# Three graph-convolution layers and one radially filtered message pass on a graph

A Trainium2 kernel in raw Bass, and a series of changes to it. Each change is traced through the code, then its result is given.

The kernel handles 12,500 nodes as 98 windows of 128 and 200,000 edges as 196 blocks of 1,024, four blocks to a round. In each pass GPSIMD gathers source rows from `table`, the vector engine builds one-hot matrices and, outside the fused first layer, splits or filters the rows, the tensor engine multiplies them into `ps_sum`, and the vector engine adds the result to `sumT`. The first layer also builds count matrices for the first 50 windows from 800 small sub-tables, whose first tile and number of extra tiles are loaded from `sub_table`, and multiplies them by the three-part features in `parts`. Between passes the scalar engine stages `sumT`, and the tensor and vector engines collect and project the node features. Counting semaphores order everything, many of them started one or two up so that two-deep buffers can run ahead.

## The inputs

The reference program's inputs, by name, type and shape:

~~~text
x: float32 [12500, 64]
src: int32 [200000]
dst: int32 [200000]
edge_attr_50: float32 [200000, 50]
L0_gnn_W1: float32 [64, 64]
L0_gnn_b1: float32 [64]
L0_gnn_W2: float32 [64, 64]
L0_gnn_b2: float32 [64]
L0_gnn_W3: float32 [64, 64]
L0_gnn_b3: float32 [64]
L1_gnn_W_pre: float32 [64, 64]
L1_gnn_b_pre: float32 [64]
L1_gnn_W_rad: float32 [64, 50]
L1_gnn_b_rad: float32 [64]
L1_gnn_W_post: float32 [64, 64]
L1_gnn_b_post: float32 [64]
~~~

## The kernel

This version passes the check below. Parts that the changes do not touch are left out, as marked.

~~~python
from contextlib import ExitStack, nullcontext
import concourse.bass as bass
import numpy as np
from concourse import mybir
F32 = mybir.dt.float32
BF16 = mybir.dt.bfloat16
F16 = mybir.dt.float16
F8 = mybir.dt.float8e4
I32 = mybir.dt.int32
ALU = mybir.AluOpType
ACT = mybir.ActivationFunctionType
AX = mybir.AxisListType
REDUCE = bass.bass_isa.ReduceOp
P = 128
NODES, EDGES, D, RADIAL = 12500, 200000, 64, 50
WINDOWS = -(-NODES // P)
LAST = NODES - (WINDOWS - 1) * P
PAD_NODES = WINDOWS * P
SPAN = 160
MORE = 128
SUMS = PAD_NODES + SPAN
BLOCK_TILES = 8
BLOCK = BLOCK_TILES * P
BLOCKS = -(-EDGES // BLOCK)
TILES = BLOCKS * BLOCK_TILES
SLOTS = 4
ROUNDS = BLOCKS // SLOTS
ROUND_TILES = SLOTS * BLOCK_TILES
GATHERED = 16 * BLOCK_TILES
GROUP = 7
GROUPS = WINDOWS // GROUP
HEAD = 50
HEAD_NODES = HEAD * P
PAIRS = HEAD // 2
SUB = 8
SETS = 4
STRIDE = 1024
TURNS = P // SUB
SUBS = HEAD * P // SUB
JOINT = SUB * WINDOWS
MAIN = 2
EXTRA = 1
UNIT = 16
GCN_LAYERS = 3
PASSES = GCN_LAYERS + 1
EPS = 1e-5
assert BLOCKS % SLOTS == 0 and SUB * WINDOWS <= STRIDE and (P // SUB) % SETS == 0 and WINDOWS % GROUP == 0 and GROUPS % 2 == 0 and HEAD % 2 == 0 and P // SUB // SETS == 4
def PROJECT(p):
    return 2 * p
def COLLECT(p):
    return 2 * p + 1
POST = 2 * GCN_LAYERS + 1
def gnn_program(nc, x, src, dst, radial, W1, b1, W2, b2, W3, b3, W_pre, b_pre, W_rad, b_rad, W_post, b_post, out):
    ctx = ExitStack()
    with ctx:
        def sbuf(name, shape, dt=F32):
            return ctx.enter_context(nc.sbuf_tensor(name, shape, dt))
        def sem(name):
            return ctx.enter_context(nc.semaphore(name))
        def cut(buffer, at, n):
            return buffer[:, at:at + n]
        table = nc.dram_tensor("table", (PAD_NODES, D), F32, kind="Internal").ap()
        table_pw = table.rearrange("(p w) f -> p w f", w=WINDOWS)
        counts = nc.dram_tensor("counts", (HEAD, P, WINDOWS * P // 4), F32, kind="Internal").ap()
# ... lines 65 to 165 left out
        B_PRE, B_POST = 3, 4
        ps = ctx.enter_context(nc.psum_tensor("ps", [P, 8, 512], F32))
# ... lines 168 to 227 left out
        dense_taken = sem("dense_taken")
        filter_ready = sem("filter_ready")
        msg_ready = sem("msg_ready")
        root_wanted = sem("root_wanted")
        root_ready = sem("root_ready")
        sums_done = sem("sums_done")
        h_ready = sem("h_ready")
        nf_staged = sem("nf_staged")
        flipped = sem("flipped")
        fn_staged = sem("fn_staged")
        z_ready = sem("z_ready")
        z_used = sem("z_used")
        table_written = sem("table_written")
        y_ready = sem("y_ready")
        exp_made = sem("exp_made")
        exp_ready = sem("exp_ready")
        out_ready = sem("out_ready")
        out_written = sem("out_written")
        N_LOADS = 4 + 5 + 5 + 2
        N_CONSTS = 10
        def groups(g, n=1):
            return bass.ds(g * GROUP, n * GROUP)
        def nodes(g):
            return bass.ds(g * (GROUP * P), GROUP * P)
        def over_features(column):
            return column.unsqueeze(2).to_broadcast((P, column.shape[1], D))
        def over_windows(row, n):
            return row.unsqueeze(1).to_broadcast((P, n, D))
        FUSED, REDO, LAST_PASS = -1, 0, GCN_LAYERS
# ... lines 257 to 282 left out
            def block(self, i, j):
                return self.round(i) * SLOTS + j
            def turn(self, i, j):
                return (i + self.before) * SLOTS + j
            def gathers(self, i):
                return (i + self.before) * GATHERED + GATHERED
        def earlier(pair):
            return nc.s_assert_within(pair - 1, 0, PAIRS - 2, skip_runtime_bounds_check_because="pair is over 0")
        def below(pair):
            return nc.s_assert_within(pair, 0, PAIRS - 1, skip_runtime_bounds_check_because="it is under pairs")
# ... lines 293 to 315 left out
        def _(sp):
# ... lines 317 to 371 left out
            with sp.Fori(0, GROUPS - 1) as g:
                sp.wait_ge(out_ready, g + 2)
                sp.dma_start(out[nodes(g), :].rearrange("(w p) f -> p w f", p=P),
                             node[:, groups(g), :]).then_inc(out_written, 16)
            sp.wait_ge(out_ready, GROUPS + 1)
            first = (GROUPS - 1) * GROUP
            sp.dma_start(out[first * P:(WINDOWS - 1) * P, :].rearrange("(w p) f -> p w f", p=P),
                         node[:, first:WINDOWS - 1, :]).then_inc(out_written, 16)
            sp.dma_start(out[(WINDOWS - 1) * P:NODES, :], node[0:LAST, WINDOWS - 1, :]).then_inc(out_written, 16)
            sp.wait_ge(out_written, 16 * (GROUPS + 1))
        @block.gpsimd
        def _(pool):
            nc.gpsimd.memset(xs[:, WINDOWS - 1, :], 0.0).then_inc(xs_cleared, 1)
            nc.gpsimd.memset(ident[:, :], 0.0).then_inc(consts_made, 1)
            nc.gpsimd.memset(one[:, :], 1.0).then_inc(consts_made, 1)
            nc.gpsimd.memset(found[:, :], 0.0).then_inc(consts_made, 1)
            nc.gpsimd.memset(sub_table[:, 2 * SUBS:], 0).then_inc(consts_made, 1)
            nc.gpsimd.iota(iota_i[:, 0:SPAN], pattern=[[1, SPAN]], base=0, channel_multiplier=0).then_inc(consts_made, 1)
            nc.gpsimd.iota(iota_i[:, SPAN:SPAN + WINDOWS], pattern=[[MORE, WINDOWS]], base=SPAN,
                           channel_multiplier=0).then_inc(consts_made, 1)
            nc.gpsimd.iota(iota_block, pattern=[[1, P], [0, BLOCK_TILES]], base=0, channel_multiplier=0,
                           allow_small_or_imprecise_dtypes=True).then_inc(consts_made, 1)
            nc.gpsimd.iota(sub_start[:, :], pattern=[[STRIDE, SUBS]], base=0, channel_multiplier=0,
                           allow_small_or_imprecise_dtypes=True).then_inc(consts_made, 1)
            nc.gpsimd.iota(block_no, pattern=[[1, BLOCKS]], base=0, channel_multiplier=0,
                           allow_small_or_imprecise_dtypes=True).then_inc(consts_made, 1)
            pool.wait_ge(consts_made, N_CONSTS - 1)
            nc.gpsimd.affine_select(out=ident[:, :], in_=ident[:, :], compare_op=ALU.not_equal, fill=1.0,
                                    base=0, pattern=[[-1, P]], channel_multiplier=1).then_inc(consts_made, 1)
            pool.wait_ge(block_range, 2)
            nc.gpsimd.partition_all_reduce(range_p1, range_p, P, REDUCE.max).then_inc(range_all, 1)
            pool.wait_ge(z_used, (PROJECT(0) + 1) * GROUPS + 2)
            nc.gpsimd.iota(iota_joint, pattern=[[1, JOINT]], base=0, channel_multiplier=0,
                           allow_small_or_imprecise_dtypes=True).then_inc(turns_made, 1)
            nc.gpsimd.iota(iota_main, pattern=[[1, P], [0, MAIN]], base=0, channel_multiplier=0,
                           allow_small_or_imprecise_dtypes=True).then_inc(turns_made, 1)
            def gather(at, i, j):
                pool.sem_inc(gather_turn, 1)
                for k in range(BLOCK_TILES):
                    c = j * BLOCK_TILES + k
                    nc.gpsimd.indirect_dma_start(
                        out=rows[:, j, k * D:(k + 1) * D], out_offset=None, in_=table[:, :],
                        in_offset=bass.IndirectOffsetOnAxis(ap=row_stage[:, c:c + 1], axis=0),
                    ).then_inc(gathered[j], 16)
            pool.wait_ge(table_written, 16 * GROUPS)
            pool.wait_ge(tail_known, 1)
            at = Pass(pool, FUSED)
            with pool.Fori(0, at.rounds) as i:
                for j in range(SLOTS):
                    pool.wait_ge(rows_staged, at.turn(i, j + 1))
                    pool.wait_ge(slot_free, at.turn(i, j + 1))
                    gather(at, i, j)
            pool.wait_ge(check_ready, 2)
            nc.gpsimd.partition_all_reduce(check[:, :], check_p[:, :], P, REDUCE.add).then_inc(check_all, 1)
            pool.wait_ge(mode_ready, 1)
            for p in range(PASSES):
                at = Pass(pool, p)
                pool.wait_ge(table_written, 16 * GROUPS * (p + 1))
                with pool.If(at.rounds > 0) if p == REDO else nullcontext():
                    with pool.Fori(0, at.rounds) as i:
                        for j in range(SLOTS):
                            pool.wait_ge(rows_staged, at.turn(i, j + 1))
                            gather(at, i, j)
                if p == GCN_LAYERS - 1:
                    pool.wait_ge(sums_done, GCN_LAYERS)
                    nc.gpsimd.memset(radial_sb[:, :, :], 1.0).then_inc(radial_ones, 1)
        @block.scalar
        def _(act):
            def square_root(n, to, of):
                act.wait_ge(root_wanted, n + 1)
                nc.scalar.activation(to, of, ACT.Sqrt).then_inc(root_ready, 1)
            def project(p):
                def features(g2, h):
                    act.wait_ge(h_ready, g2 * 2 + (p * GROUPS + h + 1))
                    nc.scalar.activation(stage_nf[:, h, :, :], node[:, groups(g2 * 2 + h), :], ACT.Relu).then_inc(nf_staged, 1)
                def transposed(g2, h):
                    act.wait_ge(flipped, g2 * 2 + (p * GROUPS + h + 1))
                    nc.scalar.copy(stage_fn[0:D, h, :], ps_t[h][0:D, 0:GROUP * P]).then_inc(fn_staged, 1)
                by_turns(act, features, transposed)
            def stage_sums(s, g2, h, rows):
                act.wait_ge(z_ready, g2 * 2 + (s * GROUPS + h - 1))
                nc.scalar.copy(stage_fn[0:rows, h, :], sumT[0:rows, nodes(g2 * 2 + h)]).then_inc(fn_staged, 1)
            act.sem_inc(sub_copied, 2)
            for h in range(2):
# ... lines 456 to 510 left out
            def closing_sums(g2, h):
                stage_sums(POST, g2, h, D)
# ... lines 513 to 520 left out
        def _(dve):
            steps = [0]
            def then(ins):
                ins.then_inc(step, 1)
                steps[0] += 1
            def settle():
                dve.wait_ge(step, steps[0])
# ... lines 528 to 549 left out
            def one_hot(to, columns, tile0, rel):
                for k in range(BLOCK_TILES):
                    one = nc.vector.tensor_scalar(to[:, k, :], columns, rel[:, bass.ds(tile0 + k, 1)], None,
                                                  ALU.is_equal)
                return one
            def tile_hots(to, columns, of):
                return nc.vector.tensor_tensor(to, columns, of.unsqueeze(1).to_broadcast(to.shape), ALU.is_equal)
            def split_rows(at, i, j):
                whole = rows[:, j, :].rearrange("p (k f) -> p k f", f=D)
                high, middle = split_upper[j % 2][:, :, 0:D], split_upper[j % 2][:, :, D:]
                def after(k):
                    dve.wait_ge(split_step, at.turn(i, j) * 3 + k)
                dve.wait_ge(gathered[j], at.gathers(i))
                nc.vector.tensor_copy(high, whole).then_inc(split_step, 1)
                dve.wait_ge(split_ready, at.turn(i, j + 1))
                after(1)
                nc.vector.tensor_tensor(rest, whole, high, ALU.subtract).then_inc(split_step, 1)
                after(2)
                nc.vector.tensor_copy(middle, rest).then_inc(split_step, 1)
                after(3)
                nc.vector.tensor_tensor(split_low[j % 2], rest, middle, ALU.subtract).then_inc(split_ready, 1)
            def add_sum(at, i, j, n):
                dve.wait_ge(summed, at.turn(i, j + 3))
                first = dve.value_load(base[0:1, bass.ds(at.block(i, j), 1)], min_val=0, max_val=NODES)
                to = sumT[0:n, bass.ds(first, SPAN)]
                dve.wait_ge(slot_free, at.turn(i, j + SLOTS))
                nc.vector.tensor_tensor(to, to, ps_sum[0:n, j % 2, 0:SPAN], ALU.add).then_inc(slot_free, 1)
            def add_more(at, i, j, sums):
                n = dve.value_load(more[0:1, bass.ds(at.block(i, j), 1)], min_val=0, max_val=WINDOWS)
                with dve.If(n > 0):
                    first = dve.value_load(base[0:1, bass.ds(at.block(i, j), 1)], min_val=0, max_val=NODES)
                    dve.wait_ge(slot_free, at.turn(i, j + SLOTS))
                    dve.sem_inc(dve_turn, 1)
                    with dve.Fori(0, n) as m:
                        nc.vector.tensor_scalar(rel_more[:, :], dst_rel[:, bass.ds(at.block(i, j) * BLOCK_TILES, BLOCK_TILES)],
                                                start[:, bass.ds(m, 1)], None, ALU.subtract).then_inc(more_rel, 1)
                        dve.wait_ge(more_rel, dve.snap(count))
                        one_hot(onehot_more, iota[:, 0:MORE], 0, rel_more).then_inc(more_ready, 1)
                        dve.wait_ge(more_summed, dve.snap(count))
                        start_at = nc.s_assert_within(
                            first + (m * MORE + SPAN), 0, NODES,
                            skip_runtime_bounds_check_because="it is at most the largest destination")
                        to = sumT[0:D, bass.ds(start_at, MORE)]
                        nc.vector.tensor_tensor(to, to, sums[0:D, :], ALU.add).then_inc(more_added, 1)
                        dve.wait_ge(more_added, dve.snap(count))
                        dve.reg_add(count, count, 1)
            def take_dense(p, i, h):
                dve.wait_ge(dense_ready, i * 2 + (p * HEAD + h + 3))
                nc.vector.tensor_reduce(dense_sum[:, h, :], ps_dense[:, h, :].rearrange("p (c f) -> p f c", c=3),
                                        AX.X, ALU.add).then_inc(dense_summed, 1)
                dve.wait_ge(dense_summed, i * 2 + (p * HEAD + h + 3))
                mine = node[:, bass.ds(i * 2 + h, 1), :].rearrange("p a f -> p (a f)")
                nc.vector.scalar_tensor_tensor(mine, dense_sum[:, h, :], 1.0 / UNIT, mine,
                                               ALU.mult, ALU.add).then_inc(dense_taken, 1)
            def split_block(at, i, j):
                dve.wait_ge(summed, at.turn(i, j + 1))
                one_hot(onehot16[:, j % 2, :, :], iota16[:, :], at.block(i, j) * BLOCK_TILES,
                        dst_rel).then_inc(onehot_ready, 1)
                split_rows(at, i, j)
            def whole_block(at, i, j):
                dve.wait_ge(summed, at.turn(i, j + 1))
                one_hot(onehot[:, j % 2, :, :], iota[:, :], at.block(i, j) * BLOCK_TILES,
                        dst_rel).then_inc(onehot_ready, 1)
                dve.sem_inc(split_step, 3)
                dve.sem_inc(split_ready, 1)
            def edge_pass(p):
                def take(pair, h):
                    take_dense(p, pair, h)
                at = Pass(dve, p)
                dense = 0 < p < GCN_LAYERS
                if p == LAST_PASS:
                    unclamp(unclamped, 0)
                if dense:
                    for taken in pair_taken:
                        dve.reg_mov(taken, 0)
                with dve.If(at.rounds > 0) if p == REDO else nullcontext():
                    if p == REDO:
                        dve.wait_ge(node_back, 16)
                        nc.vector.memset(sumT[:, :], 0.0).then_inc(redo_step, 1)
                        dve.wait_ge(redo_step, 1)
                        unclamp(redo_step, 1)
                    with dve.Fori(0, at.rounds) as i:
                        for j in range(SLOTS):
                            if p < GCN_LAYERS:
                                split_block(at, i, j)
                            else:
                                dve.wait_ge(summed, at.turn(i, j + 1))
                                one_hot(onehot[:, j % 2, :, :], iota[:, :], at.block(i, j) * BLOCK_TILES,
                                        dst_rel).then_inc(onehot_ready, 1)
                                dve.wait_ge(filter_ready, i * SLOTS + (j + 1))
                                dve.wait_ge(gathered[j], at.gathers(i))
                                nc.vector.tensor_tensor(msg[:, j % 2, :], rows[:, j, :], ps_filt[:, j % 2, :],
                                                        ALU.mult).then_inc(msg_ready, 1)
                            if dense:
                                if j % 2:
                                    dense_turn(dve, pair_taken[0], at.pairs, take, 0, True)
                                else:
                                    dense_turn(dve, pair_taken[1], dve.snap(pair_taken[0]), take, 1, True)
                            if j:
                                add_sum(at, i, j - 1, P if p < GCN_LAYERS else D)
                            add_more(at, i, j, ps_more)
                        add_sum(at, i, SLOTS - 1, P if p < GCN_LAYERS else D)
                if dense:
                    dense_turn(dve, pair_taken[1], dve.snap(pair_taken[0]), take, 1, True)
                    dense_rest(dve, at.pairs, pair_taken[0], take)
                dve.drain().then_inc(sums_done, 1)
# ... lines 656 to 753 left out
                                       ps_sub.rearrange("a b (s w) -> a b s w", w=HEAD)))
            settle()
            then(nc.vector.memset(sub_tmp, 0.0))
            settle()
            then(nc.vector.tensor_tensor_scan(sub_end, sub_count, sub_tmp, 0.0, ALU.add, ALU.add))
            settle()
            def sets_of(subs):
                return subs.rearrange("a (s k) -> a s k", k=SETS)
            def shifted(to, of):
                then(nc.vector.tensor_copy(sub_i, of))
                settle()
                then(nc.vector.tensor_single_scalar(to, sets_of(sub_i), 7, ALU.logical_shift_right))
                settle()
            then(nc.vector.tensor_tensor(sub_tmp, sub_end, sub_count, ALU.subtract))
            settle()
            shifted(sub_tile, sub_tmp)
            then(nc.vector.tensor_scalar(sub_tmp, sub_end, -1.0, 0.0, ALU.add, ALU.max))
            settle()
            shifted(sub_more, sub_tmp)
            then(nc.vector.tensor_tensor(sets_of(sub_tmp), sub_more, sub_tile, ALU.subtract))
            settle()
            then(nc.vector.tensor_scalar(sub_tmp, sub_tmp, float(1 - MAIN + EXTRA - 1), 0.0, ALU.add, ALU.max))
            settle()
            then(nc.vector.tensor_copy(sub_i, sub_tmp))
            settle()
            nc.vector.tensor_single_scalar(sub_more, sets_of(sub_i), EXTRA.bit_length() - 1,
                                           ALU.logical_shift_right).then_inc(sub_ready, 1)
            dve.wait_ge(sub_ready, 1)
            then(nc.vector.memset(sumT[:, HEAD_NODES:], 0.0))
            nc.vector.tensor_reduce(check_p[:, 1:2], deg[:, 0:HEAD], AX.X, ALU.add).then_inc(check_ready, 1)
            dve.wait_ge(check_ready, 1)
            nc.vector.tensor_scalar(deg[:, :], deg[:, :], 1.0, None, ALU.add).then_inc(root_wanted, 1)
# ... lines 786 to 788 left out
            for turn in extra_turn:
                dve.reg_mov(turn, 1)
            def joint_hot(to, sub, t):
                return nc.vector.tensor_scalar(to, iota_joint, sub_start[:, bass.ds(sub, 1)], joint_of[:, bass.ds(t, 1)],
                                               ALU.add, ALU.is_equal)
            def extra_hots(a, sub, t):
                turn = dve.snap(extra_turn[a], min_val=1, max_val=1 << 16)
                dve.wait_ge(extra_used[a], turn)
                tile_hots(src_extra[a], iota_main[:, :, 0:EXTRA], src_rem[:, bass.ds(t, EXTRA)])
                for k in range(EXTRA):
                    made = joint_hot(joint_extra[a][k], sub, t + k)
                made.then_inc(extra_ready[a], 1)
                dve.reg_add(extra_turn[a], extra_turn[a], 1)
            def extra_tile(t0, step):
                return nc.s_assert_within(
                    t0 + step * EXTRA + MAIN, 0, TILES - EXTRA,
                    skip_runtime_bounds_check_because="an edge of the head lies in the tile, and the last "
                                                      "EXTRA tiles hold none")
# ... lines 807 to 809 left out
            tile_regs = [dve.alloc_register(f"dve_tile{a}") for a in range(SETS)]
            more_regs = [dve.alloc_register(f"dve_more{a}") for a in range(SETS)]
            def z_of(s, g2, h):
                dve.wait_ge(z_ready, g2 * 2 + (s * GROUPS + h + 1))
                return ps_z[:, h, 0:GROUP * D].rearrange("p (w f) -> p w f", f=D)
            def project(p):
                with dve.Fori(0, GROUPS // 2) as g2:
                    for h in range(2):
                        mine = node[:, groups(g2 * 2 + h), :]
                        z = z_of(PROJECT(p), g2, h)
                        if p < GCN_LAYERS:
                            nc.vector.tensor_tensor(mine, z, over_features(dinv[:, groups(g2 * 2 + h)]),
                                                    ALU.mult).then_inc(z_used, 1)
                        else:
                            nc.vector.tensor_tensor(mine, z, over_windows(bias[:, B_PRE, :], GROUP),
                                                    ALU.add).then_inc(z_used, 1)
                if p:
                    then(nc.vector.memset(sumT[:, :], 0.0))
                settle()
                if p < GCN_LAYERS:
                    at = steps[0]
                    dve.wait_ge(z_used, (PROJECT(p) + 1) * GROUPS + 2)
                    with dve.Fori(0, GROUPS) as g:
                        mine = node[:, groups(g), :]
                        part = [parts[:, groups(g), c * D:(c + 1) * D] for c in range(3)]
                        def after(k):
                            dve.wait_ge(step, g * 4 + (at + k))
                        after(0)
                        nc.vector.tensor_copy(part[0], mine).then_inc(step, 1)
                        after(1)
                        nc.vector.tensor_tensor(tmp[:, :, :], mine, part[0], ALU.subtract).then_inc(step, 1)
                        after(2)
                        nc.vector.tensor_copy(part[1], tmp[:, :, :]).then_inc(step, 1)
                        after(3)
                        nc.vector.tensor_tensor(part[2], tmp[:, :, :], part[1], ALU.subtract).then_inc(step, 1)
                    steps[0] += 4 * GROUPS
                    settle()
                    dve.drain().then_inc(parts_ready, 1)
            def subs(s4):
                for a in range(SETS):
                    sub = s4 * SETS + a
                    t0 = counted(tile_regs[a], EDGES // P)
                    n = counted(more_regs[a], TILES // EXTRA)
                    if a == SETS - 1:
                        dve.load(tile_regs + more_regs, sub_table[0:1, bass.ds((s4 + 1) * (2 * SETS), 2 * SETS)])
                    dve.wait_ge(main_used, s4 * SETS + (a + 1))
                    tile_hots(src_main[a], iota_main, src_rem[:, bass.ds(t0, MAIN)])
                    for k in range(MAIN):
                        made = joint_hot(joint_main[a][k], sub, t0 + k)
                    made.then_inc(main_ready, 1)
                    with dve.If(n > 0):
                        with dve.If(n > 1):
                            with dve.Fori(0, n >> 1) as m2:
                                for b in range(2):
                                    extra_hots(b, sub, extra_tile(t0, m2 * 2 + b))
                        with dve.If((n & 1) > 0):
                            extra_hots(0, sub, extra_tile(t0, n - 1))
            def keep_found(i, h):
                dve.wait_ge(sub_copied, i * (2 * TURNS) + ((h + 1) * TURNS + 2))
                dve.wait_ge(found_kept, i * 2 + (h + 2))
                nc.vector.tensor_tensor(found[:, :], found[:, :], found_ring[:, h, :], ALU.add).then_inc(found_kept, 1)
            def build_and_first_layer():
                dve.wait_ge(table_written, 16 * GROUPS)
                at = Pass(dve, FUSED)
                with dve.Fori(0, PAIRS) as i:
                    for j in range(SLOTS):
                        h = j // 2
                        for q in range(2):
                            subs(i * (2 * P // SUB // SETS) + (j * 2 + q))
                        if j == 0:
                            with dve.If(i > 0):
                                last = earlier(i)
                                take_dense(0, last, 0)
                                keep_found(last, 1)
                                with dve.If(last < at.rounds):
                                    add_sum(at, last, SLOTS - 1, D)
                        if j == 2:
                            with dve.If(i > 0):
                                take_dense(0, earlier(i), 1)
                            keep_found(i, 0)
                        with dve.If(i < at.rounds):
                            whole_block(at, i, j)
                            if j:
                                add_sum(at, i, j - 1, D)
                            add_more(at, i, j, ps_more_fused[j % 2])
                keep_found(PAIRS - 1, 1)
                with dve.If(at.rounds > PAIRS - 1):
                    add_sum(at, PAIRS - 1, SLOTS - 1, D)
                with dve.If(at.rounds > PAIRS):
                    with dve.Fori(PAIRS, at.rounds) as i:
                        for j in range(SLOTS):
                            whole_block(at, i, j)
                            if j:
                                add_sum(at, i, j - 1, D)
                            add_more(at, i, j, ps_more_fused[j % 2])
                        add_sum(at, i, SLOTS - 1, D)
            count = dve.alloc_register("dve_count")
            dve.reg_mov(count, 1)
            dve.sem_inc(split_ready, 1)
            dve.sem_inc(found_kept, 2)
            layernorm(2)
            project(0)
# ... lines 912 to 914 left out
            build_and_first_layer()
            dve.wait_ge(sub_copied, SUBS + 2)
            dve.wait_ge(found_kept, HEAD + 2)
            nc.vector.tensor_reduce(check_p[:, 0:1], found[:, :], AX.X, ALU.add).then_inc(check_ready, 1)
            dve.wait_ge(main_used, SUBS + SETS)
            then(nc.vector.memset(sumT[:, 0:HEAD_NODES], 0.0))
            take_dense(0, PAIRS - 1, 0)
# ... lines 922 to 937 left out
            nc.vector.tensor_copy(mode[:, 2:7], mode_f[:, 2:7]).then_inc(mode_ready, 1)
            dve.wait_ge(mode_ready, 1)
            pair_taken = [dve.alloc_register(f"dve_pair{h}") for h in range(2)]
            for p in range(PASSES):
                if p:
                    project(p)
                if p < GCN_LAYERS:
                    dve.wait_ge(table_written, 16 * GROUPS * (p + 1))
                edge_pass(p)
                if p == GCN_LAYERS:
                    break
                if p == GCN_LAYERS - 1:
                    then(nc.vector.memset(xs[:, WINDOWS - 1, :], 0.0))
# ... lines 951 to 955 left out
                with dve.Fori(0, GROUPS // 2) as g2:
                    for h in range(2):
                        g = g2 * 2 + h
                        mine = node[:, groups(g), :]
                        z = z_of(COLLECT(p), g2, h)
                        def after(k):
                            dve.wait_ge(step, g2 * (2 * n_steps) + (at + h * n_steps + k))
                        nc.vector.tensor_tensor(mine, mine, z, ALU.add).then_inc(z_used, 1)
                        dve.wait_ge(z_used, g2 * 2 + (COLLECT(p) * GROUPS + h + 3))
                        nc.vector.tensor_tensor(mine, mine, over_features(dinv[:, groups(g)]), ALU.mult).then_inc(step, 1)
                        after(1)
                        b = over_windows(bias[:, p, :], GROUP)
                        if p < GCN_LAYERS - 1:
                            nc.vector.tensor_tensor(mine, mine, b, ALU.add).then_inc(h_ready, 1)
                        else:
                            nc.vector.tensor_tensor(mine, mine, b, ALU.add).then_inc(step, 1)
# ... lines 972 to 987 left out
                def after(k):
                    dve.wait_ge(step, g2 * 4 + (at + h * 2 + k))
# ... lines 990 to 998 left out
        def _(pe):
            def project(p, w):
                s = PROJECT(p)
                def flip(g2, h):
                    pe.wait_ge(nf_staged, g2 * 2 + (p * GROUPS + h + 1))
                    pe.sem_inc(pe_turn, 1)
                    for i in range(GROUP):
                        t = nc.tensor.transpose(ps_t[h][0:D, i * P:(i + 1) * P], stage_nf[:, h, i, :], ident[:, :])
                    t.then_inc(flipped, 1)
                def multiply(g2, h):
                    product_z(s, g2, h, w)
                by_turns(pe, flip, multiply)
# ... lines 1011 to 1018 left out
            def product(to, j, mats, messages):
                for k in range(BLOCK_TILES):
                    of = msg[:, j % 2, k * D:(k + 1) * D] if messages else rows[:, j, k * D:(k + 1) * D]
                    s = nc.tensor.matmul(to, of, mats[:, k, :], start=(k == 0), stop=(k == BLOCK_TILES - 1))
                return s
            def product_split(to, j):
                for k in range(BLOCK_TILES):
                    mat = onehot16[:, j % 2, k, :]
                    nc.tensor.matmul(to, split_upper[j % 2][:, k, :], mat, start=(k == 0), stop=False,
                                     skip_group_check=True)
                    s = nc.tensor.matmul(to[0:D, :], split_low[j % 2][:, k, :], mat, start=False,
                                         stop=(k == BLOCK_TILES - 1), skip_group_check=True)
                return s
            def dense_window(p, i, h):
                pe.wait_ge(counts_loaded[h], i * 16 + (16 * (p - 1) * PAIRS + 16))
                pe.wait_ge(dense_taken, i * 2 + (p * HEAD + h + 1))
                pe.sem_inc(pe_turn, 1)
                for q in range(WINDOWS):
                    d = nc.tensor.matmul(ps_dense[:, h, :], count_ring[:, h, q, :], parts[:, q, :],
                                         start=(q == 0), stop=(q == WINDOWS - 1))
                d.then_inc(dense_ready, 1)
            def more_products(at, i, j, sums, messages):
                n = pe.value_load(more[0:1, bass.ds(at.block(i, j), 1)], min_val=0, max_val=WINDOWS)
                with pe.If(n > 0):
                    with pe.Fori(0, n):
                        pe.wait_ge(more_ready, pe.snap(count))
                        product(sums[0:D, :], j, onehot_more, messages).then_inc(more_summed, 1)
                        pe.reg_add(count, count, 1)
            def split_block(at, i, j, sums):
                pe.wait_ge(slot_free, at.turn(i, j + SLOTS - 1))
                pe.wait_ge(onehot_ready, at.turn(i, j + 1))
                pe.wait_ge(split_ready, at.turn(i, j + 2))
                product_split(ps_sum[:, j % 2, 0:SPAN], j).then_inc(summed, 1)
                more_products(at, i, j, sums, False)
            def whole_block(at, i, j, sums):
                pe.wait_ge(slot_free, at.turn(i, j + SLOTS - 1))
                pe.wait_ge(gathered[j], at.gathers(i))
                pe.wait_ge(onehot_ready, at.turn(i, j + 1))
                product(ps_sum[0:D, j % 2, 0:SPAN], j, onehot[:, j % 2, :, :], False).then_inc(summed, 1)
                more_products(at, i, j, sums, False)
            def edge_pass(p):
                def dense(pair, h):
                    dense_window(p, pair, h)
                messages = p == GCN_LAYERS
                at = Pass(pe, p)
                with_dense = 0 < p < GCN_LAYERS
                if with_dense:
                    pe.wait_ge(parts_ready, p + 1)
                    pe.reg_mov(pair_next, 0)
                with pe.If(at.rounds > 0) if p == REDO else nullcontext():
                    with pe.Fori(0, at.rounds) as i:
                        for j in range(SLOTS):
                            if messages:
                                pe.wait_ge(radial_loaded[j], i * 16 + 16)
                                for k in range(BLOCK_TILES):
                                    f = nc.tensor.matmul(ps_filt[:, j % 2, k * D:(k + 1) * D],
                                                         radial_sb[:, j, k * P:(k + 1) * P], w_rad[:, :],
                                                         start=True, stop=True)
                                f.then_inc(filter_ready, 1)
                                pe.wait_ge(msg_ready, i * SLOTS + (j + 1))
                                pe.wait_ge(slot_free, at.turn(i, j + SLOTS - 1))
                                pe.wait_ge(onehot_ready, at.turn(i, j + 1))
                                product(ps_sum[0:D, j % 2, 0:SPAN], j, onehot[:, j % 2, :, :], True).then_inc(summed, 1)
                                more_products(at, i, j, ps_more, True)
                            else:
                                split_block(at, i, j, ps_more)
                            if with_dense:
                                dense_turn(pe, pair_next, at.pairs, dense, j % 2, j % 2 == 1)
                if with_dense:
                    dense_rest(pe, at.pairs, pair_next, dense)
# ... lines 1089 to 1116 left out
            for turn in extra_turn:
                pe.reg_mov(turn, 1)
            def joint_tile(to, sources, joint, k, first):
                for c in range(2):
                    m = nc.tensor.matmul(to[:, c, :], sources[:, :, k], joint[k][:, c * (JOINT // 2):(c + 1) * (JOINT // 2)],
                                         start=first, stop=True, skip_group_check=not first)
                return m
            cuts = [0, WINDOWS // 2, WINDOWS]
            def dense_part(i, h, part):
                if part == 0:
                    pe.wait_ge(sub_copied, i * (2 * TURNS) + ((h + 1) * TURNS + 2))
                    pe.wait_ge(dense_taken, i * 2 + (h + 1))
                    pe.sem_inc(pe_turn, 1)
                for q in range(cuts[part], cuts[part + 1]):
                    d = nc.tensor.matmul(ps_dense[:, h, :], count_ring[:, h, q, :], parts[:, q, :],
                                         start=(q == 0), stop=(q == WINDOWS - 1))
                if part == 1:
                    d.then_inc(dense_ready, 1)
            def extra_tiles(to, a):
                pe.wait_ge(extra_ready[a], pe.snap(extra_turn[a]))
                for k in range(EXTRA):
                    m = joint_tile(to, src_extra[a], joint_extra[a], k, False)
                m.then_inc(extra_used[a], 1)
                pe.reg_add(extra_turn[a], extra_turn[a], 1)
            more_regs = [pe.alloc_register(f"pe_more{a}") for a in range(SETS)]
            def subs(s4):
                for a in range(SETS):
                    n = nc.s_assert_within(pe.snap(more_regs[a]), 0, TILES // EXTRA,
                                           skip_runtime_bounds_check_because="it was made from a count of edges")
                    if a == SETS - 1:
                        pe.load(more_regs, sub_table[0:1, bass.ds((s4 + 1) * (2 * SETS) + SETS, SETS)])
                    to = ps_count[a % 2]
                    def main_begins():
                        pe.wait_ge(sub_copied, s4 * SETS + (a + 1))
                        pe.wait_ge(main_ready, s4 * SETS + (a + 1))
                        pe.sem_inc(pe_turn, 1)
                        for k in range(MAIN - 1):
                            joint_tile(to, src_main[a], joint_main[a], k, k == 0)
                    def main_ends():
                        joint_tile(to, src_main[a], joint_main[a], MAIN - 1, False).then_inc(main_used, 1)
                    with pe.If(n > 0):
                        main_begins()
                        with pe.If(n > 1):
                            with pe.Fori(0, n >> 1):
                                for b in range(2):
                                    extra_tiles(to, b)
                        with pe.If((n & 1) > 0):
                            extra_tiles(to, 0)
                        main_ends()
                    with pe.Else():
                        main_begins()
                        main_ends()
            def build_and_first_layer():
                at = Pass(pe, FUSED)
                with pe.Fori(0, PAIRS) as i:
                    for j in range(SLOTS):
                        with pe.Fori(0, 2) as q:
                            subs(i * (2 * P // SUB // SETS) + j * 2 + q)
                        if j < 2:
                            with pe.If(i > 0):
                                dense_part(earlier(i), 1, j)
                        else:
                            dense_part(i, 0, j - 2)
                        with pe.If(i < at.rounds):
                            whole_block(at, i, j, ps_more_fused[j % 2])
                for part in range(2):
                    dense_part(PAIRS - 1, 1, part)
                with pe.If(at.rounds > PAIRS):
                    with pe.Fori(PAIRS, at.rounds) as i:
                        for j in range(SLOTS):
                            whole_block(at, i, j, ps_more_fused[j % 2])
            count = pe.alloc_register("pe_count")
            pe.reg_mov(count, 1)
            pair_next = pe.alloc_register("pe_pair")
            project(0, w_gcn[0][:, :])
            pe.wait_ge(z_used, (PROJECT(0) + 1) * GROUPS + 2)
            pe.wait_ge(parts_ready, 1)
            pe.wait_ge(sub_ready, 1)
# ... lines 1195 to 1209 left out
def kernel(x, src, dst, edge_attr_50, L0_gnn_W1, L0_gnn_b1, L0_gnn_W2, L0_gnn_b2, L0_gnn_W3, L0_gnn_b3,
# ... lines 1211 to 1216 left out
    def row(b):
        return np.ascontiguousarray(np.asarray(b).reshape(1, -1))
    def turned(w):
        return np.ascontiguousarray(np.asarray(w).T)
# ... lines 1221 to 1235 left out
    args = {name: nc.dram_tensor(f"in_{name}", a.shape, mybir.dt.from_np(a.dtype), kind="ExternalInput").ap()
            for name, a in arrays.items()}
    out = nc.dram_tensor("out", (NODES, D), F32, kind="ExternalOutput").ap()
# ... lines 1239 to 1242 left out
~~~

## The check

Each version is built for the chip and then run in the instruction-level simulator with its race detector on. The run must end, and the outputs must be finite and agree with the reference within bounds. A version can fail by a data race (a PSUM bank conflict among them), a semaphore race, a deadlock, NaN or inf, wrong values, a read of memory that it has not written, or a refusal by the build. The simulator fills memory that was never written with NaN and refuses most reads of bytes that still belong to an earlier tile.

## Change 1, to the kernel above

This one passes the check and is taken as given; some later changes start from it.

~~~diff
--- before.py
+++ after.py
@@ -762,21 +762,21 @@
             def shifted(to, of):
                 then(nc.vector.tensor_copy(sub_i, of))
                 settle()
-                then(nc.vector.tensor_single_scalar(to, sets_of(sub_i), 7, ALU.logical_shift_right))
+                then(nc.vector.tensor_single_scalar(to, sub_i, 7, ALU.logical_shift_right))
                 settle()
             then(nc.vector.tensor_tensor(sub_tmp, sub_end, sub_count, ALU.subtract))
             settle()
-            shifted(sub_tile, sub_tmp)
+            shifted(sub_tile[:, :], sub_tmp)
             then(nc.vector.tensor_scalar(sub_tmp, sub_end, -1.0, 0.0, ALU.add, ALU.max))
             settle()
-            shifted(sub_more, sub_tmp)
-            then(nc.vector.tensor_tensor(sets_of(sub_tmp), sub_more, sub_tile, ALU.subtract))
+            shifted(sub_more[:, :], sub_tmp)
+            then(nc.vector.tensor_tensor(sub_tmp, sub_more[:, :], sub_tile[:, :], ALU.subtract))
             settle()
             then(nc.vector.tensor_scalar(sub_tmp, sub_tmp, float(1 - MAIN + EXTRA - 1), 0.0, ALU.add, ALU.max))
             settle()
             then(nc.vector.tensor_copy(sub_i, sub_tmp))
             settle()
-            nc.vector.tensor_single_scalar(sub_more, sets_of(sub_i), EXTRA.bit_length() - 1,
+            nc.vector.tensor_single_scalar(sub_more[:, :], sub_i, EXTRA.bit_length() - 1,
                                            ALU.logical_shift_right).then_inc(sub_ready, 1)
             dve.wait_ge(sub_ready, 1)
             then(nc.vector.memset(sumT[:, HEAD_NODES:], 0.0))
~~~

## Change 2, to the kernel above

~~~diff
--- before.py
+++ after.py
@@ -874,23 +874,23 @@
                 with dve.Fori(0, PAIRS) as i:
                     for j in range(SLOTS):
                         h = j // 2
-                        for q in range(2):
-                            subs(i * (2 * P // SUB // SETS) + (j * 2 + q))
+                        with dve.Fori(0, P // SUB // SETS // 2) as q:
+                            subs(i * (2 * P // SUB // SETS) + j * (P // SUB // SETS // 2) + q)
                         if j == 0:
                             with dve.If(i > 0):
                                 last = earlier(i)
                                 take_dense(0, last, 0)
                                 keep_found(last, 1)
                                 with dve.If(last < at.rounds):
-                                    add_sum(at, last, SLOTS - 1, D)
+                                    add_sum(at, last, SLOTS - 1, P)
                         if j == 2:
                             with dve.If(i > 0):
                                 take_dense(0, earlier(i), 1)
                             keep_found(i, 0)
                         with dve.If(i < at.rounds):
-                            whole_block(at, i, j)
+                            split_block(at, i, j)
                             if j:
-                                add_sum(at, i, j - 1, D)
+                                add_sum(at, i, j - 1, P)
                             add_more(at, i, j, ps_more_fused[j % 2])
                 keep_found(PAIRS - 1, 1)
                 with dve.If(at.rounds > PAIRS - 1):
~~~

The change makes the vector engine's paired-rounds loop in `build_and_first_layer` run `subs` in a `dve.Fori`, call `split_block` for `whole_block`, and pass `P` to `add_sum`. Two things are to be checked: whether the one-hot buffer that the tensor engine's `whole_block` reads is the one filled for that block, and whether all `P` partitions of `ps_sum` that `add_sum` reads were written for it.

In the paired rounds the vector engine's `split_block` writes `onehot16[:, j % 2, :, :]` and raises `onehot_ready`. The tensor engine still calls `whole_block`, which waits for `onehot_ready` at `at.turn(i, j + 1)` and passes `onehot[:, j % 2, :, :]` and the unsplit `rows` to `product`. Per block the counts are unchanged, one `onehot_ready`, three `split_step` and one `split_ready`, so nothing stalls. The matrix multiplied is not the one made for the block, though, and that wrong sum would show when outputs are compared.

`product` writes `ps_sum[0:D, j % 2, 0:SPAN]`, which is 64 partitions of 160 columns. At j = 1 the call `add_sum(at, i, j - 1, P)` waits on `summed` and reads `ps_sum[0:n, j % 2, 0:SPAN]` with n = 128. Partitions 64 to 127 would come from the `D:` columns of `split_upper` in `product_split`, which the tensor engine does not call in this phase. The addition also reads bytes on partitions 64 to 127 of `ps_sum` that nothing has written, and the run stops there, before any output can be compared.

Verdict: it reads memory that it has not written, or goes out of bounds.

Result: the version read memory that it had not written, or went out of bounds.

~~~text
RuntimeError: Attempt to read data for psum tensor ps (id: 1) accessed memory that's partially uninitialized
~~~

## Change 3, on top of change 1

~~~diff
--- before.py
+++ after.py
@@ -606,12 +606,6 @@
                 one_hot(onehot16[:, j % 2, :, :], iota16[:, :], at.block(i, j) * BLOCK_TILES,
                         dst_rel).then_inc(onehot_ready, 1)
                 split_rows(at, i, j)
-            def whole_block(at, i, j):
-                dve.wait_ge(summed, at.turn(i, j + 1))
-                one_hot(onehot[:, j % 2, :, :], iota[:, :], at.block(i, j) * BLOCK_TILES,
-                        dst_rel).then_inc(onehot_ready, 1)
-                dve.sem_inc(split_step, 3)
-                dve.sem_inc(split_ready, 1)
             def edge_pass(p):
                 def take(pair, h):
                     take_dense(p, pair, h)
@@ -762,7 +756,7 @@
             def shifted(to, of):
                 then(nc.vector.tensor_copy(sub_i, of))
                 settle()
-                then(nc.vector.tensor_single_scalar(to, sub_i, 7, ALU.logical_shift_right))
+                then(nc.vector.tensor_single_scalar(to, sets_of(sub_i), 7, ALU.logical_shift_right))
                 settle()
             then(nc.vector.tensor_tensor(sub_tmp, sub_end, sub_count, ALU.subtract))
             settle()
@@ -874,35 +868,35 @@
                 with dve.Fori(0, PAIRS) as i:
                     for j in range(SLOTS):
                         h = j // 2
-                        for q in range(2):
-                            subs(i * (2 * P // SUB // SETS) + (j * 2 + q))
+                        with dve.Fori(0, P // SUB // SETS // 2) as q:
+                            subs(i * (2 * P // SUB // SETS) + j * (P // SUB // SETS // 2) + q)
                         if j == 0:
                             with dve.If(i > 0):
                                 last = earlier(i)
                                 take_dense(0, last, 0)
                                 keep_found(last, 1)
                                 with dve.If(last < at.rounds):
-                                    add_sum(at, last, SLOTS - 1, D)
+                                    add_sum(at, last, SLOTS - 1, P)
                         if j == 2:
                             with dve.If(i > 0):
                                 take_dense(0, earlier(i), 1)
                             keep_found(i, 0)
                         with dve.If(i < at.rounds):
-                            whole_block(at, i, j)
+                            split_block(at, i, j)
                             if j:
-                                add_sum(at, i, j - 1, D)
+                                add_sum(at, i, j - 1, P)
                             add_more(at, i, j, ps_more_fused[j % 2])
                 keep_found(PAIRS - 1, 1)
                 with dve.If(at.rounds > PAIRS - 1):
-                    add_sum(at, PAIRS - 1, SLOTS - 1, D)
+                    add_sum(at, PAIRS - 1, SLOTS - 1, P)
                 with dve.If(at.rounds > PAIRS):
                     with dve.Fori(PAIRS, at.rounds) as i:
                         for j in range(SLOTS):
-                            whole_block(at, i, j)
+                            split_block(at, i, j)
                             if j:
-                                add_sum(at, i, j - 1, D)
+                                add_sum(at, i, j - 1, P)
                             add_more(at, i, j, ps_more_fused[j % 2])
-                        add_sum(at, i, SLOTS - 1, D)
+                        add_sum(at, i, SLOTS - 1, P)
             count = dve.alloc_register("dve_count")
             dve.reg_mov(count, 1)
             dve.sem_inc(split_ready, 1)
@@ -1050,12 +1044,6 @@
                 pe.wait_ge(split_ready, at.turn(i, j + 2))
                 product_split(ps_sum[:, j % 2, 0:SPAN], j).then_inc(summed, 1)
                 more_products(at, i, j, sums, False)
-            def whole_block(at, i, j, sums):
-                pe.wait_ge(slot_free, at.turn(i, j + SLOTS - 1))
-                pe.wait_ge(gathered[j], at.gathers(i))
-                pe.wait_ge(onehot_ready, at.turn(i, j + 1))
-                product(ps_sum[0:D, j % 2, 0:SPAN], j, onehot[:, j % 2, :, :], False).then_inc(summed, 1)
-                more_products(at, i, j, sums, False)
             def edge_pass(p):
                 def dense(pair, h):
                     dense_window(p, pair, h)
@@ -1121,7 +1109,7 @@
                     m = nc.tensor.matmul(to[:, c, :], sources[:, :, k], joint[k][:, c * (JOINT // 2):(c + 1) * (JOINT // 2)],
                                          start=first, stop=True, skip_group_check=not first)
                 return m
-            cuts = [0, WINDOWS // 2, WINDOWS]
+            cuts = [0, 25, 50, 74, WINDOWS]
             def dense_part(i, h, part):
                 if part == 0:
                     pe.wait_ge(sub_copied, i * (2 * TURNS) + ((h + 1) * TURNS + 2))
@@ -1130,7 +1118,7 @@
                 for q in range(cuts[part], cuts[part + 1]):
                     d = nc.tensor.matmul(ps_dense[:, h, :], count_ring[:, h, q, :], parts[:, q, :],
                                          start=(q == 0), stop=(q == WINDOWS - 1))
-                if part == 1:
+                if part == 3:
                     d.then_inc(dense_ready, 1)
             def extra_tiles(to, a):
                 pe.wait_ge(extra_ready[a], pe.snap(extra_turn[a]))
@@ -1170,21 +1158,21 @@
                 at = Pass(pe, FUSED)
                 with pe.Fori(0, PAIRS) as i:
                     for j in range(SLOTS):
-                        with pe.Fori(0, 2) as q:
-                            subs(i * (2 * P // SUB // SETS) + j * 2 + q)
-                        if j < 2:
-                            with pe.If(i > 0):
-                                dense_part(earlier(i), 1, j)
-                        else:
-                            dense_part(i, 0, j - 2)
+                        for q in range(2):
+                            subs(i * (2 * P // SUB // SETS) + (j * 2 + q))
+                            if j < 2:
+                                with pe.If(i > 0):
+                                    dense_part(earlier(i), 1, j * 2 + q)
+                            else:
+                                dense_part(i, 0, (j - 2) * 2 + q)
                         with pe.If(i < at.rounds):
-                            whole_block(at, i, j, ps_more_fused[j % 2])
-                for part in range(2):
+                            split_block(at, i, j, ps_more_fused[j % 2])
+                for part in range(4):
                     dense_part(PAIRS - 1, 1, part)
                 with pe.If(at.rounds > PAIRS):
                     with pe.Fori(PAIRS, at.rounds) as i:
                         for j in range(SLOTS):
-                            whole_block(at, i, j, ps_more_fused[j % 2])
+                            split_block(at, i, j, ps_more_fused[j % 2])
             count = pe.alloc_register("pe_count")
             pe.reg_mov(count, 1)
             pair_next = pe.alloc_register("pe_pair")
~~~

The change moves both engines' first layer from `whole_block` to `split_block`, adds `P` rows in `add_sum`, cuts `dense_part` into four, swaps which engine unrolls `subs`, and restores `sets_of` in `shifted`. Two things are to be checked: whether `onehot_ready` and `split_ready` admit `product_split` only to its own block's operands, and whether the four parts cover `WINDOWS` once before `dense_ready` rises.

The vector engine's `split_block` fills `onehot16[:, j % 2, :, :]`, then `split_rows` makes the high part and, behind `after(1)` to `after(3)`, the rest, middle and low parts; the low part raises `split_ready`. `dve.sem_inc(split_ready, 1)` starts that count at one, so the tensor engine's wait for `at.turn(i, j + 2)` needs the block's own low part, and `at.turn(i, j + 1)` on `onehot_ready` needs its own matrix. For reuse, `add_sum` takes block j's product as `summed` at j + 3, and the refill waits for j + 1, two products earlier: the previous user of that half. `product_split` starts on all 128 partitions, so `add_sum` with `P` reads written rows.

WINDOWS is 98, and `cuts` yields 25, 25, 24 and 24. For h = 0 parts 0 to 3 run at j = 2 and 3; for h = 1 they run at j = 0 and 1 of the next pair, and after the loop for the last pair. `start` falls on window 0, `stop` on window 97, and only part 3 raises `dense_ready`. Both engines visit set i * 8 + j * 2 + q.

Verdict: it passes the check.

Result: the version passed the check.

## Change 4, on top of change 3

~~~diff
--- before.py
+++ after.py
@@ -244,7 +244,7 @@
         out_ready = sem("out_ready")
         out_written = sem("out_written")
         N_LOADS = 4 + 5 + 5 + 2
-        N_CONSTS = 10
+        N_CONSTS = 9
         def groups(g, n=1):
             return bass.ds(g * GROUP, n * GROUP)
         def nodes(g):
@@ -385,7 +385,6 @@
             nc.gpsimd.memset(ident[:, :], 0.0).then_inc(consts_made, 1)
             nc.gpsimd.memset(one[:, :], 1.0).then_inc(consts_made, 1)
             nc.gpsimd.memset(found[:, :], 0.0).then_inc(consts_made, 1)
-            nc.gpsimd.memset(sub_table[:, 2 * SUBS:], 0).then_inc(consts_made, 1)
             nc.gpsimd.iota(iota_i[:, 0:SPAN], pattern=[[1, SPAN]], base=0, channel_multiplier=0).then_inc(consts_made, 1)
             nc.gpsimd.iota(iota_i[:, SPAN:SPAN + WINDOWS], pattern=[[MORE, WINDOWS]], base=SPAN,
                            channel_multiplier=0).then_inc(consts_made, 1)
@@ -760,17 +759,17 @@
                 settle()
             then(nc.vector.tensor_tensor(sub_tmp, sub_end, sub_count, ALU.subtract))
             settle()
-            shifted(sub_tile[:, :], sub_tmp)
+            shifted(sub_tile, sub_tmp)
             then(nc.vector.tensor_scalar(sub_tmp, sub_end, -1.0, 0.0, ALU.add, ALU.max))
             settle()
-            shifted(sub_more[:, :], sub_tmp)
-            then(nc.vector.tensor_tensor(sub_tmp, sub_more[:, :], sub_tile[:, :], ALU.subtract))
+            shifted(sub_more, sub_tmp)
+            then(nc.vector.tensor_tensor(sets_of(sub_tmp), sub_more, sub_tile, ALU.subtract))
             settle()
             then(nc.vector.tensor_scalar(sub_tmp, sub_tmp, float(1 - MAIN + EXTRA - 1), 0.0, ALU.add, ALU.max))
             settle()
             then(nc.vector.tensor_copy(sub_i, sub_tmp))
             settle()
-            nc.vector.tensor_single_scalar(sub_more[:, :], sub_i, EXTRA.bit_length() - 1,
+            nc.vector.tensor_single_scalar(sub_more, sets_of(sub_i), EXTRA.bit_length() - 1,
                                            ALU.logical_shift_right).then_inc(sub_ready, 1)
             dve.wait_ge(sub_ready, 1)
             then(nc.vector.memset(sumT[:, HEAD_NODES:], 0.0))
~~~

The change drops the memset of `sub_table[:, 2 * SUBS:]`, lowers `N_CONSTS` to 9, and restores `sets_of` and the plain `sub_tile` and `sub_more` operands. Two things are to be checked: whether the increments of `consts_made` match the waits on `N_CONSTS` and `N_CONSTS - 1`, and whether every column of `sub_table` that the loads in `subs` read, the last `s4` included, has been written.

The GPSIMD queue now raises `consts_made` nine times: three memsets, five iotas and `affine_select`. The wait for `N_CONSTS - 1` is for the eight before `affine_select`, and a wait for `N_CONSTS` needs all nine. These counts match. The regrouping by `sets_of` only splits a row of 800 into 200 sets of 4 and moves no element.

The shifts fill 800 tiles and 800 counts, which is 2 * SUBS = 1600 columns, 0 to 1599. `subs` is called with i * 8 + j * 2 + q, at most 24 * 8 + 3 * 2 + 1 = 199. At a = 3 each call fetches the next set: `dve.load` reads eight columns from `(s4 + 1) * (2 * SETS)`, so for 199 it reads 1600 to 1607, and `pe.load` reads 1604 to 1607.

Those columns are the range `sub_table[:, 2 * SUBS:]` whose memset the diff deletes, so the last load reads memory never written. The values belong to set 200, which no call processes, so no result depends on them; the simulator's rule is what is broken.

Verdict: it reads memory that it has not written, or goes out of bounds.

Result: the version read memory that it had not written, or went out of bounds.

~~~text
RuntimeError: Attempt to read data for sbuf tensor sub_table (id: 34) accessed memory that's uninitialized
~~~

## Change 5, on top of change 1

~~~diff
--- before.py
+++ after.py
@@ -231,6 +231,7 @@
         root_wanted = sem("root_wanted")
         root_ready = sem("root_ready")
         sums_done = sem("sums_done")
+        sums_cleared = sem("sums_cleared")
         h_ready = sem("h_ready")
         nf_staged = sem("nf_staged")
         flipped = sem("flipped")
@@ -426,6 +427,9 @@
             pool.wait_ge(mode_ready, 1)
             for p in range(PASSES):
                 at = Pass(pool, p)
+                if p:
+                    pool.wait_ge(fn_staged, (COLLECT(p - 1) + 1) * GROUPS)
+                    nc.gpsimd.memset(sumT[:, :], 0.0).then_inc(sums_cleared, 1)
                 pool.wait_ge(table_written, 16 * GROUPS * (p + 1))
                 with pool.If(at.rounds > 0) if p == REDO else nullcontext():
                     with pool.Fori(0, at.rounds) as i:
@@ -757,8 +761,6 @@
             settle()
             then(nc.vector.tensor_tensor_scan(sub_end, sub_count, sub_tmp, 0.0, ALU.add, ALU.add))
             settle()
-            def sets_of(subs):
-                return subs.rearrange("a (s k) -> a s k", k=SETS)
             def shifted(to, of):
                 then(nc.vector.tensor_copy(sub_i, of))
                 settle()
@@ -813,6 +815,21 @@
                 dve.wait_ge(z_ready, g2 * 2 + (s * GROUPS + h + 1))
                 return ps_z[:, h, 0:GROUP * D].rearrange("p (w f) -> p w f", f=D)
             def project(p):
+                settle()
+                at = steps[0]
+                def parts_of(g2, h, mine):
+                    part = [parts[:, groups(g2 * 2 + h), c * D:(c + 1) * D] for c in range(3)]
+                    def after(k):
+                        dve.wait_ge(step, g2 * 8 + (at + h * 4 + k))
+                    dve.wait_ge(z_used, g2 * 2 + (PROJECT(p) * GROUPS + h + 3))
+                    after(0)
+                    nc.vector.tensor_copy(part[0], mine).then_inc(step, 1)
+                    after(1)
+                    nc.vector.tensor_tensor(tmp[:, :, :], mine, part[0], ALU.subtract).then_inc(step, 1)
+                    after(2)
+                    nc.vector.tensor_copy(part[1], tmp[:, :, :]).then_inc(step, 1)
+                    after(3)
+                    nc.vector.tensor_tensor(part[2], tmp[:, :, :], part[1], ALU.subtract).then_inc(step, 1)
                 with dve.Fori(0, GROUPS // 2) as g2:
                     for h in range(2):
                         mine = node[:, groups(g2 * 2 + h), :]
@@ -820,28 +837,11 @@
                         if p < GCN_LAYERS:
                             nc.vector.tensor_tensor(mine, z, over_features(dinv[:, groups(g2 * 2 + h)]),
                                                     ALU.mult).then_inc(z_used, 1)
+                            parts_of(g2, h, mine)
                         else:
                             nc.vector.tensor_tensor(mine, z, over_windows(bias[:, B_PRE, :], GROUP),
                                                     ALU.add).then_inc(z_used, 1)
-                if p:
-                    then(nc.vector.memset(sumT[:, :], 0.0))
-                settle()
                 if p < GCN_LAYERS:
-                    at = steps[0]
-                    dve.wait_ge(z_used, (PROJECT(p) + 1) * GROUPS + 2)
-                    with dve.Fori(0, GROUPS) as g:
-                        mine = node[:, groups(g), :]
-                        part = [parts[:, groups(g), c * D:(c + 1) * D] for c in range(3)]
-                        def after(k):
-                            dve.wait_ge(step, g * 4 + (at + k))
-                        after(0)
-                        nc.vector.tensor_copy(part[0], mine).then_inc(step, 1)
-                        after(1)
-                        nc.vector.tensor_tensor(tmp[:, :, :], mine, part[0], ALU.subtract).then_inc(step, 1)
-                        after(2)
-                        nc.vector.tensor_copy(part[1], tmp[:, :, :]).then_inc(step, 1)
-                        after(3)
-                        nc.vector.tensor_tensor(part[2], tmp[:, :, :], part[1], ALU.subtract).then_inc(step, 1)
                     steps[0] += 4 * GROUPS
                     settle()
                     dve.drain().then_inc(parts_ready, 1)
@@ -858,12 +858,8 @@
                         made = joint_hot(joint_main[a][k], sub, t0 + k)
                     made.then_inc(main_ready, 1)
                     with dve.If(n > 0):
-                        with dve.If(n > 1):
-                            with dve.Fori(0, n >> 1) as m2:
-                                for b in range(2):
-                                    extra_hots(b, sub, extra_tile(t0, m2 * 2 + b))
-                        with dve.If((n & 1) > 0):
-                            extra_hots(0, sub, extra_tile(t0, n - 1))
+                        with dve.Fori(0, n) as m:
+                            extra_hots(a % 2, sub, extra_tile(t0, m))
             def keep_found(i, h):
                 dve.wait_ge(sub_copied, i * (2 * TURNS) + ((h + 1) * TURNS + 2))
                 dve.wait_ge(found_kept, i * 2 + (h + 2))
@@ -941,6 +937,7 @@
             for p in range(PASSES):
                 if p:
                     project(p)
+                    dve.wait_ge(sums_cleared, p)
                 if p < GCN_LAYERS:
                     dve.wait_ge(table_written, 16 * GROUPS * (p + 1))
                 edge_pass(p)
@@ -1156,12 +1153,8 @@
                         joint_tile(to, src_main[a], joint_main[a], MAIN - 1, False).then_inc(main_used, 1)
                     with pe.If(n > 0):
                         main_begins()
-                        with pe.If(n > 1):
-                            with pe.Fori(0, n >> 1):
-                                for b in range(2):
-                                    extra_tiles(to, b)
-                        with pe.If((n & 1) > 0):
-                            extra_tiles(to, 0)
+                        with pe.Fori(0, n):
+                            extra_tiles(to, a % 2)
                         main_ends()
                     with pe.Else():
                         main_begins()
~~~

The change moves the clearing of `sumT` between passes to GPSIMD, makes `parts` inside the projection loop, alternates extra buffers by `a % 2`, and removes `sets_of`. Two things are to be checked: whether the waits on `fn_staged` and `sums_cleared` keep the memset apart from every other access to `sumT`, and whether `parts_of` writes `parts` and `tmp` only when their earlier contents are no longer needed.

`fn_staged` rises once per group, 14 times for each projection and each collection. The GPSIMD wait for `(COLLECT(p - 1) + 1) * GROUPS` is 28, 56 and 84 for p = 1, 2 and 3, which counts every `stage_sums` copy out of `sumT` for pass p - 1. Those copies follow that pass's additions. The vector engine's own memset is gone from `project`, and `dve.wait_ge(sums_cleared, p)` stands before `edge_pass(p)`, so the next additions follow the clear. The collection needs no later GPSIMD work, so the wait closes no circle.

`parts_of` waits on `z_used` for its own group's product, then on `step` at `at + 4g + k` for group g = 2 * g2 + h. `after(0)` of each group thus needs all four steps of the group before, the last reader of `tmp` included; 14 groups add the 56 booked by `steps[0] += 4 * GROUPS`. The old `parts` were read by dense matmuls whose last one raises `dense_ready`, and `take_dense` waits for it in the earlier pass. The extra tiles use buffer `a % 2` and the same n on both engines.

Verdict: it passes the check.

Result: the version passed the check.

## Change 6, to the kernel above

~~~diff
--- before.py
+++ after.py
@@ -231,6 +231,7 @@
         root_wanted = sem("root_wanted")
         root_ready = sem("root_ready")
         sums_done = sem("sums_done")
+        sums_cleared = sem("sums_cleared")
         h_ready = sem("h_ready")
         nf_staged = sem("nf_staged")
         flipped = sem("flipped")
@@ -426,6 +427,9 @@
             pool.wait_ge(mode_ready, 1)
             for p in range(PASSES):
                 at = Pass(pool, p)
+                if p:
+                    pool.wait_ge(fn_staged, (COLLECT(p - 1) + 1) * GROUPS)
+                    nc.gpsimd.memset(sumT[:, :], 0.0).then_inc(sums_cleared, 1)
                 pool.wait_ge(table_written, 16 * GROUPS * (p + 1))
                 with pool.If(at.rounds > 0) if p == REDO else nullcontext():
                     with pool.Fori(0, at.rounds) as i:
@@ -858,12 +862,8 @@
                         made = joint_hot(joint_main[a][k], sub, t0 + k)
                     made.then_inc(main_ready, 1)
                     with dve.If(n > 0):
-                        with dve.If(n > 1):
-                            with dve.Fori(0, n >> 1) as m2:
-                                for b in range(2):
-                                    extra_hots(b, sub, extra_tile(t0, m2 * 2 + b))
-                        with dve.If((n & 1) > 0):
-                            extra_hots(0, sub, extra_tile(t0, n - 1))
+                        with dve.Fori(0, n) as m:
+                            extra_hots(a % 2, sub, extra_tile(t0, m))
             def keep_found(i, h):
                 dve.wait_ge(sub_copied, i * (2 * TURNS) + ((h + 1) * TURNS + 2))
                 dve.wait_ge(found_kept, i * 2 + (h + 2))
@@ -941,6 +941,7 @@
             for p in range(PASSES):
                 if p:
                     project(p)
+                    dve.wait_ge(sums_cleared, p)
                 if p < GCN_LAYERS:
                     dve.wait_ge(table_written, 16 * GROUPS * (p + 1))
                 edge_pass(p)
@@ -1156,12 +1157,8 @@
                         joint_tile(to, src_main[a], joint_main[a], MAIN - 1, False).then_inc(main_used, 1)
                     with pe.If(n > 0):
                         main_begins()
-                        with pe.If(n > 1):
-                            with pe.Fori(0, n >> 1):
-                                for b in range(2):
-                                    extra_tiles(to, b)
-                        with pe.If((n & 1) > 0):
-                            extra_tiles(to, 0)
+                        with pe.Fori(0, n):
+                            extra_tiles(to, a % 2)
                         main_ends()
                     with pe.Else():
                         main_begins()
~~~

The change adds a GPSIMD memset of `sumT` before each pass after the first, signalled by `sums_cleared`, and runs extra tiles in one loop using buffer `a % 2`. Two things are to be checked: whether `extra_hots` and `extra_tiles` take the same buffer and turn for each tile, and whether the GPSIMD memset is ordered against every other access to `sumT`, including the memset in `project`.

Both engines take n from the same count column of `sub_table` and loop n times on buffer `a % 2`. Each engine starts that buffer's `extra_turn` at 1, and `extra_hots` and `extra_tiles` add one per tile, so `extra_ready` and `extra_used` meet turn by turn, and tile m is t0 + m + 2.

GPSIMD clears `sumT` for pass p once `fn_staged` reaches `(COLLECT(p - 1) + 1) * GROUPS`, 28 for p = 1, when the scalar engine has copied the old sums. `project(p)` on the vector engine still holds `then(nc.vector.memset(sumT[:, :], 0.0))` under `if p:`, after its own loop over z. The vector engine waits for `sums_cleared` only after `project(p)` returns, and the GPSIMD wait says nothing of the vector engine's memset.

From p = 1 on, two engines therefore write all of `sumT` with no semaphore between the writes: a data race. Both store 0.0, and `settle()` and `sums_cleared` put the additions behind both, so a chip would keep the right bytes; the race detector's rule is what is broken.

Verdict: it fails with a data race.

Result: the version failed with a data race.

~~~text
RaceCondition: Single-core race (core 0)
WRITE(sumT) without proper synchronization with prior op WRITE(sumT) which is Pool instruction #504, but this WRITE is only synchronized with Pool instructions through #503.
Prior Instruction I-706 :  PL Memset wait:S[fn_staged]>=28 out=[dt.float32@sumT_set:[[12704, 128], [1, 12704]]] mode=Const constant=0  update:S[sums_cleared]++1
Current Instruction I-6875 : DVE Memset out=[dt.float32@sumT_set:[[12704, 128], [1, 12704]]] mode=Const constant=0  update:S[step]++1
~~~
